# A change to a kernel

A Trainium2 kernel in Tile for eight cores. Each change is traced through the code before it is run; then its result is given, and at the end why.

## The inputs

From the reference program:

~~~python
kernel_name = 'mk_cond_seq_d4_seqx_r8_976508'
~~~

The reference program's inputs, by name, type and shape, before any split over the cores:

~~~text
x: bfloat16 [16, 128, 128]
cond_256: bfloat16 [16, 32]
fside_BxS_0: bfloat16 [16, 128]
L0_cond_norm_w: bfloat16 [128, 32]
L0_cond_up_w: bfloat16 [1024, 128]
L0_cond_down_w: bfloat16 [128, 512]
L1_cond_W_t1: bfloat16 [128, 32]
L1_cond_b_t1: bfloat16 [128]
L1_cond_W_t2: bfloat16 [128, 128]
L1_cond_b_t2: bfloat16 [128]
L1_cond_W_c: bfloat16 [768, 128]
L1_cond_b_c: bfloat16 [768]
L1_cond_W_qkv: bfloat16 [384, 128]
L1_cond_b_qkv: bfloat16 [384]
L1_cond_W_o: bfloat16 [128, 128]
L1_cond_b_o: bfloat16 [128]
L1_cond_W_f1: bfloat16 [512, 128]
L1_cond_b_f1: bfloat16 [512]
L1_cond_W_f2: bfloat16 [128, 512]
L1_cond_b_f2: bfloat16 [128]
L2_cond_weight: bfloat16 [128]
L2_cond_bias: bfloat16 [128]
L2_cond_lin_w: bfloat16 [128, 32]
L2_cond_lin_b: bfloat16 [128]
L3_cond_Wd: bfloat16 [128, 128]
L3_cond_bd: bfloat16 [128]
L3_cond_Wu: bfloat16 [128, 128]
L3_cond_bu: bfloat16 [128]
L3_cond_Wdd: bfloat16 [16384, 32]
L3_cond_bdd: bfloat16 [16384]
L3_cond_Wdu: bfloat16 [16384, 32]
L3_cond_bdu: bfloat16 [16384]
~~~

## The kernel

This version passes the check below. Lines that stand in the diff are not repeated here, as marked.

~~~python
import math
from concourse import bass, mybir
_N_CORES = 8
F32 = mybir.dt.float32
BF = mybir.dt.bfloat16
F16 = mybir.dt.float16
ALU = mybir.AluOpType
ACT = mybir.ActivationFunctionType
AX = mybir.AxisListType
CORES = ("core_a", "core_b", "hbm")
GROUPS = [list(range(8))]
RND = 1536.0
def input_shard_spec():
    return {
        "x": (CORES, None, None),
        "fside_BxS_0": (CORES, None),
        "L3_cond_Wdd": (CORES, None),
        "L3_cond_bdd": (CORES,),
        "L3_cond_Wdu": (CORES, None),
        "L3_cond_bdu": (CORES,),
        "L3_cond_Wd": (CORES, None),
        "L3_cond_Wu": (CORES, None),
    }
def kernel(tc, ins, outs):
    nc = tc.nc
    ins = {k: v[tuple(slice(None) for _ in v.shape)] for k, v in ins.items()}
    out = outs[0][:, :, :]
    V, S, G, T = nc.vector, nc.scalar, nc.gpsimd, nc.tensor
    with (
        tc.sbuf_pool(name="w", bufs=1) as wp,
        tc.sbuf_pool(name="a", bufs=2) as ap,
        tc.psum_pool(name="ps", bufs=8) as pp,
    ):
# ... lines 34 to 110 stand in the diff
        xTp = ps(BF)
        for i in range(2):
            T.transpose(xTp[:, i * 128:(i + 1) * 128], xin[:, i], idb[:])
# ... lines 114 to 128 stand in the diff
        xlT = wp.tile([128, 2, 128], BF, name="xlT")
        for i in range(2):
            V.tensor_scalar(out=xsT[:, i], in0=xTp[:, i * 128:(i + 1) * 128], scalar1=scl[:, i:i + 1],
                            scalar2=None, op0=ALU.mult)
            V.scalar_tensor_tensor(out=xlT[:, i], in0=xTp[:, i * 128:(i + 1) * 128], scalar=scl[:, i:i + 1],
                                   in1=xsT[:, i], op0=ALU.mult, op1=ALU.subtract)
        def transposed(dst, srcs, ident, eng, dt=BF):
            p = ps(dt)
# ... lines 137 to 149 stand in the diff
        T.matmul(wsp[:, 0:1], lhsT=ones[:], rhs=wab[:], start=True, stop=True)
        wmean = wp.tile([128, 1], F32, name="wmean")
# ... lines 152 to 163 stand in the diff
        for b in range(4):
            T.transpose(tp[:, b * 128:(b + 1) * 128], w2v[:, b], idh[:])
        V.tensor_scalar(out=tern[:], in0=tp[:, 0:512], scalar1=-RND, scalar2=None, op0=ALU.add)
        x1 = []
        for i in range(2):
            gp = ps()
            T.matmul(gp[:], lhsT=xsT[:, i], rhs=upT[:, 1], start=True, stop=False)
            T.matmul(gp[:], lhsT=xlT[:, i], rhs=upT[:, 1], start=False, stop=True)
            vp = ps()
            T.matmul(vp[:], lhsT=xsT[:, i], rhs=upT[:, 0], start=True, stop=False)
            T.matmul(vp[:], lhsT=xlT[:, i], rhs=upT[:, 0], start=False, stop=True)
# ... lines 175 to 193 stand in the diff
            qT = ap.tile([128, 512], BF, name="qT")
            V.tensor_scalar(out=qT[:], in0=qp[:, 0:512], scalar1=-RND, scalar2=None, op0=ALU.add)
            yp = ps()
            for b in range(4):
                sl = slice(b * 128, (b + 1) * 128)
                T.matmul(yp[:, 0:128], lhsT=qT[:, sl], rhs=tern[:, sl], start=b == 0, stop=b == 3)
# ... lines 200 to 233 stand in the diff
        V.scalar_tensor_tensor(out=t2[:], in0=t2p[:, 0:2], scalar=0.5, in1=ce[:], op0=ALU.mult, op1=ALU.add)
        t2s = wp.tile([128, 2], BF, name="t2s")
        silu2(t2s[:], t2[:])
        cp = ps()
        for j in range(6):
            T.matmul(cp[:, 2 * j:2 * j + 2], lhsT=wcT[:, j * 128:(j + 1) * 128], rhs=t2s[:], start=True, stop=True)
# ... lines 240 to 272 stand in the diff
        hTp = ps(BF)
        T.transpose(hTp[:, 0:128], hrow[:], idb[:])
        hb = wp.tile([128, 2, 16], F32, name="hb")
        for m in range(2):
            V.tensor_scalar(out=hb[:, m], in0=hTp[:, 32 * m:32 * m + 16], scalar1=0.1, scalar2=None, op0=ALU.mult)
            V.tensor_tensor(out=hb[:, m], in0=hTp[:, 64 + 32 * m:80 + 32 * m], in1=hb[:, m], op=ALU.add)
        snd = wp.tile([128, 8, 2, 2, 16], BF, name="snd")
# ... lines 280 to 286 stand in the diff
                         rhs=cblk[:].rearrange("p a b -> p (a b)"), start=True, stop=True)
            for b2 in range(2):
                V.scalar_tensor_tensor(
# ... lines 290 to 303 stand in the diff
            mv = ap.tile([128, 2], F32, name="mv")
            V.bn_aggr(out=mv[:], in_=st[:])
            ve = ap.tile([128, 1], F32, name="ve")
            V.tensor_scalar(out=ve[:], in0=mv[:, 1:2], scalar1=eps_, scalar2=None, op0=ALU.add)
            r = ap.tile([128, 1], F32, name="r")
            G.tensor_tensor(out=r[:], in0=ve[:], in1=nhalf[:, 0:1], op=ALU.pow)
            xn = ap.tile([128, 128], BF, name="xn")
            V.tensor_scalar(out=xn[:], in0=xx, scalar1=mv[:, 0:1], scalar2=r[:], op0=ALU.subtract, op1=ALU.mult)
# ... lines 312 to 322 stand in the diff
            tp_ = ln(x1[i][:], i, 1e-5)
            hT = ap.tile([128, 128], BF, name="hT")
            V.tensor_scalar(out=hT[:], in0=tp_[:, 0:128], scalar1=cc[:, 0, i:i + 1], scalar2=cc[:, 1, i:i + 1],
                            op0=ALU.mult, op1=ALU.add)
            qk = ps()
            T.matmul(qk[:, 0:128], lhsT=qkvT[:, 0:128], rhs=hT[:], start=True, stop=True)
# ... lines 329 to 341 stand in the diff
            for c in range(4):
                sp = ps()
                r0 = slice(32 * c, 32 * c + 32)
                for g_ in range(4):
                    T.matmul(sp[:, g_ * 128:(g_ + 1) * 128], lhsT=qm[r0, g_], rhs=kT[r0, :], start=True, stop=True)
                with nc.allow_low_precision("row max in bf16"):
                    V.tensor_reduce(nm[:, 32 * c:32 * c + 4], sp[:].rearrange("p (g k) -> p g k", g=4), AX.X, ALU.max, negate=True)
            mp = ps(BF)
            T.transpose(mp[:, 0:128], nm[:], idb[:])
            nmT = ap.tile([128, 128], BF, name="nmT")
            V.tensor_copy(nmT[:], mp[:, 0:128])
            ex = ap.tile([128, 16, 128], BF, name="ex")
            for c in range(4):
                sp = ps()
                r0 = slice(32 * c, 32 * c + 32)
                T.matmul(sp[:], lhsT=kT[r0, :], rhs=qm[r0].rearrange("p g q -> p (g q)"), start=True, stop=False, skip_group_check=True)
                for g_ in range(4):
                    hh = 32 * c + g_
                    T.matmul(sp[:, g_ * 128:(g_ + 1) * 128], lhsT=idb[r0, hh:hh + 1].to_broadcast([32, 128]),
                             rhs=nmT[r0, :], start=False, stop=True, skip_group_check=True)
                S.activation(out=ex[:, 4 * c:4 * c + 4].rearrange("p g q -> p (g q)"), in_=sp[:], func=ACT.Exp, scale=isq)
            op_ = ps()
            for hh in range(16):
                T.matmul(op_[:, hh * 9:(hh + 1) * 9], lhsT=ex[:, hh], rhs=va[:, hh], start=True, stop=True)
            ov = op_[:, 0:144].rearrange("p (h e) -> p h e", h=16)
            rd = ap.tile([128, 16], F32, name="rd")
            V.reciprocal(rd[:].unsqueeze(2), ov[:, :, 8:9])
            on = ap.tile([128, 16, 8], BF, name="on")
            V.tensor_tensor(out=on[:], in0=ov[:, :, 0:8], in1=rd[:].unsqueeze(2).to_broadcast([128, 16, 8]), op=ALU.mult)
            otp = ps(BF)
            T.transpose(otp[:, 0:128], on[:].rearrange("p h e -> p (h e)"), idb[:])
            oT = ap.tile([128, 128], BF, name="oT")
            V.tensor_copy(oT[:], otp[:, 0:128])
            pp_ = ps()
            T.matmul(pp_[:, 0:128], lhsT=onb[:], rhs=bo[i][:], start=True, stop=False)
            T.matmul(pp_[:, 0:128], lhsT=oT[:], rhs=woT[i][:], start=False, stop=True)
# ... lines 378 to 385 stand in the diff
                            op0=ALU.mult, op1=ALU.add)
            fp = ps()
            bv4 = bf1[:].rearrange("o (p b) -> o b p", b=4)
            for b in range(4):
                sl = slice(b * 128, (b + 1) * 128)
                T.matmul(fp[:, sl], lhsT=bv4[:, b], rhs=onb[0:1, :], start=True, stop=False)
                T.matmul(fp[:, sl], lhsT=f1T[:, sl], rhs=hT[:], start=False, stop=True)
            gT = ap.tile([128, 512], BF, name="gT")
            S.activation(out=gT[:], in_=fp[:], func=ACT.Gelu_apprx_tanh)
            yp = ps()
            T.matmul(yp[:, 0:128], lhsT=onb[:], rhs=bf2[i][:], start=True, stop=False)
            for b in range(4):
                sl = slice(b * 128, (b + 1) * 128)
                T.matmul(yp[:, 0:128], lhsT=gT[:, sl], rhs=f2T[i][:, sl], start=False, stop=b == 3)
            x3 = ap.tile([128, 128], F32, name="x3")
            V.tensor_tensor(out=x3[:], in0=yp[:, 0:128], in1=x2[i][:], op=ALU.add)
# ... lines 402 to 420 stand in the diff
~~~

## The check

Each version is built for the chip and then run in the instruction-level simulator with its race detector on. The run must end, and the outputs must be finite and agree with the reference within bounds. A version can fail by a data race, a semaphore race, a deadlock, NaN or inf, wrong values, a read of memory that it has not written, or a refusal by the build. The simulator fills memory that was never written with NaN and refuses most reads of bytes that still belong to an earlier tile. Tile gives a tile its slot at its first write; tiles of one tag take their slots in the order in which the code first writes them, while other ready work may be reordered; a deadlock over slots is found when the kernel is built. The race detector takes semaphore waits and drains, with what follows from them, as order. Queue order serves between TensorE's matmuls and transposes, except in the row-tile case below; on another engine it does not order a compute instruction's write after an earlier compute instruction's read, whatever the distance. It also counts as data races, when nothing orders them, two engines on one PSUM bank and 32-partition quadrant, reads included; two matmuls from different row tiles of one tiling mode into one bank and quadrant; and two Pool instructions in which different Q7 cores both read or both write the same 16 partitions, the cores being counted from each operand's start partition. A wait on an engine's compute instruction covers its earlier compute instructions. Most reads of SBUF or PSUM bytes last written under another tensor's name are refused, padding included.

## Change 1, to the kernel above

~~~diff
--- before.py
+++ after.py
@@ -34,77 +34,84 @@
         def ps(dt=F32):
             return pp.tile([128, 512 if dt == F32 else 1024], dt, tag="ps", name="ps")
         pid = V.partition_id()
-        xin = wp.tile([128, 2, 128], BF, name="xin")
-        nc.sync.dma_start(out=xin[:], in_=ins["x"].rearrange("b t d -> t b d"))
-        cnd = wp.tile([16, 4, 32], BF, name="cnd")
-        nc.scalar.dma_start(
-            out=cnd[:], in_=ins["cond_256"].unsqueeze(1).to_broadcast([16, 4, 32])
-        )
+        def load(eng, shape, name, src):
+            t = wp.tile(shape, BF, name=name)
+            eng.dma_start(out=t[:], in_=src)
+            return t
+        I = ins
+        xin = load(nc.sync, [128, 2, 128], "xin", I["x"].rearrange("b t d -> t b d"))
+        cnd = load(nc.scalar, [16, 4, 32], "cnd", I["cond_256"].unsqueeze(1).to_broadcast([16, 4, 32]))
         s3 = wp.tile([128, 3, 32], BF, name="s3")
-        nc.scalar.dma_start(out=s3[:, 0, :], in_=ins["L0_cond_norm_w"])
+        nc.scalar.dma_start(out=s3[:, 0, :], in_=I["L0_cond_norm_w"])
         upw = wp.tile([128, 2, 4, 128], BF, name="upw")
-        up = ins["L0_cond_up_w"].rearrange("(s p b) d -> p s b d", s=2, p=128)
+        up = I["L0_cond_up_w"].rearrange("(s p b) d -> p s b d", s=2, p=128)
         nc.sync.dma_start(out=upw[:, 1], in_=up[:, 1])
         nc.sync.dma_start(out=upw[:, 0], in_=up[:, 0])
-        dnw = wp.tile([128, 512], BF, name="dnw")
-        nc.sync.dma_start(out=dnw[:], in_=ins["L0_cond_down_w"])
-        nc.scalar.dma_start(out=s3[:, 1, :], in_=ins["L1_cond_W_t1"])
-        nc.scalar.dma_start(out=s3[:, 2, :], in_=ins["L2_cond_lin_w"])
-        rows = wp.tile([32, 128], BF, name="rows")
-        V.memset(rows[:], 0.0)
-        rl = [("L1_cond_b_t1", 0, 1), ("L1_cond_b_t2", 1, 1), ("L1_cond_b_c", 2, 6),
-              ("L1_cond_b_qkv", 8, 3), ("L1_cond_b_o", 11, 1), ("L1_cond_b_f2", 12, 1),
-              ("L2_cond_weight", 13, 1), ("L2_cond_bias", 14, 1), ("L2_cond_lin_b", 15, 1),
-              ("L3_cond_bd", 16, 1), ("L3_cond_bu", 17, 1)]
-        wt2 = wp.tile([128, 128], BF, name="wt2")
-        G.dma_start(out=wt2[:], in_=ins["L1_cond_W_t2"])
-        for nm, r, n in rl:
-            G.dma_start(out=rows[r:r + n, :], in_=ins[nm].rearrange("(j d) -> j d", j=n))
-        G.dma_start(out=rows[18:20, :], in_=ins["fside_BxS_0"])
-        wc = wp.tile([128, 6, 128], BF, name="wc")
-        nc.sync.dma_start(out=wc[:], in_=ins["L1_cond_W_c"].rearrange("(j p) d -> p j d", p=128))
-        wqkv = wp.tile([128, 3, 128], BF, name="wqkv")
-        nc.sync.dma_start(out=wqkv[:], in_=ins["L1_cond_W_qkv"].rearrange("(j p) d -> p j d", p=128))
-        wo = wp.tile([128, 128], BF, name="wo")
-        nc.sync.dma_start(out=wo[:], in_=ins["L1_cond_W_o"])
-        bvb = wp.tile([128, 128], BF, name="bvb")
-        nc.sync.dma_start(out=bvb[:], in_=ins["L1_cond_b_qkv"][256:384].partition_broadcast(128))
-        wf1 = wp.tile([128, 4, 128], BF, name="wf1")
-        nc.sync.dma_start(out=wf1[:], in_=ins["L1_cond_W_f1"].rearrange("(p b) d -> p b d", p=128))
-        bf1 = wp.tile([1, 512], BF, name="bf1")
-        nc.sync.dma_start(out=bf1[:], in_=ins["L1_cond_b_f1"].unsqueeze(0))
-        wf2 = wp.tile([128, 512], BF, name="wf2")
-        nc.sync.dma_start(out=wf2[:], in_=ins["L1_cond_W_f2"])
-        hw = wp.tile([128, 2, 16, 32], BF, name="hw")
-        nc.sync.dma_start(out=hw[:, 0], in_=ins["L3_cond_Wdd"].rearrange("(l p) h -> p l h", p=128))
-        nc.sync.dma_start(out=hw[:, 1], in_=ins["L3_cond_Wdu"].rearrange("(l p) h -> p l h", p=128))
-        hrow = wp.tile([128, 128], BF, name="hrow")
-        nc.sync.dma_start(out=hrow[0:16, :], in_=ins["L3_cond_bdd"].rearrange("(l p) -> l p", p=128))
-        nc.sync.dma_start(out=hrow[32:48, :], in_=ins["L3_cond_bdu"].rearrange("(l p) -> l p", p=128))
-        nc.sync.dma_start(out=hrow[64:80, :], in_=ins["L3_cond_Wd"])
-        nc.sync.dma_start(out=hrow[96:112, :], in_=ins["L3_cond_Wu"])
+        dnw = load(nc.sync, [128, 512], "dnw", I["L0_cond_down_w"])
+        nc.scalar.dma_start(out=s3[:, 1, :], in_=I["L1_cond_W_t1"])
+        nc.scalar.dma_start(out=s3[:, 2, :], in_=I["L2_cond_lin_w"])
+        S.preload_act_table(ACT.Gelu)
         idb = wp.tile([128, 128], BF, name="idb")
         G.memset(idb[:], 0.0)
         G.affine_select(out=idb[:], in_=idb[:], compare_op=ALU.not_equal, fill=1.0, base=0,
                         pattern=[[-1, 128]], channel_multiplier=1)
-        idh = wp.tile([128, 128], F16, name="idh")
-        V.tensor_copy(idh[:], idb[:])
+        rowsA = wp.tile([16, 128], BF, name="rowsA")
+        rowsB = wp.tile([16, 128], BF, name="rowsB")
+        V.memset(rowsA[:], 0.0)
+        V.memset(rowsB[:], 0.0)
+        def rows(eng, t, nm, r, n):
+            src = I[nm] if nm == "fside_BxS_0" else I[nm].rearrange("(j d) -> j d", j=n)
+            eng.dma_start(out=t[r:r + n, :], in_=src)
+        rows(G, rowsA, "L1_cond_b_t1", 0, 1)
+        wt2 = load(G, [128, 128], "wt2", I["L1_cond_W_t2"])
+        rows(G, rowsA, "L1_cond_b_t2", 1, 1)
+        rows(G, rowsA, "fside_BxS_0", 9, 2)
+        rows(G, rowsA, "L1_cond_b_c", 2, 6)
+        rows(G, rowsA, "L2_cond_lin_b", 8, 1)
+        rows(nc.sync, rowsB, "L1_cond_b_qkv", 0, 3)
+        wc = load(nc.sync, [128, 6, 128], "wc", I["L1_cond_W_c"].rearrange("(p j) d -> p j d", p=128))
+        wqkv = load(nc.sync, [128, 3, 128], "wqkv", I["L1_cond_W_qkv"].rearrange("(p j) d -> p j d", p=128))
+        rows(G, rowsB, "L1_cond_b_o", 3, 1)
+        rows(G, rowsB, "L1_cond_b_f2", 4, 1)
+        rows(G, rowsB, "L2_cond_weight", 5, 1)
+        rows(G, rowsB, "L2_cond_bias", 6, 1)
+        rows(G, rowsB, "L3_cond_bd", 7, 1)
+        rows(G, rowsB, "L3_cond_bu", 8, 1)
+        bvb = load(nc.sync, [128, 128], "bvb", I["L1_cond_b_qkv"][256:384].partition_broadcast(128))
+        wo = load(nc.sync, [128, 128], "wo", I["L1_cond_W_o"])
+        hrow = wp.tile([128, 128], BF, name="hrow")
+        V.memset(hrow[:], 0.0)
+        nc.sync.dma_start(out=hrow[0:16, :], in_=I["L3_cond_bdd"].rearrange("(l p) -> l p", p=128))
+        nc.sync.dma_start(out=hrow[32:48, :], in_=I["L3_cond_bdu"].rearrange("(l p) -> l p", p=128))
+        nc.sync.dma_start(out=hrow[64:80, :], in_=I["L3_cond_Wd"])
+        nc.sync.dma_start(out=hrow[96:112, :], in_=I["L3_cond_Wu"])
+        hw = wp.tile([128, 2, 16, 32], BF, name="hw")
+        nc.sync.dma_start(out=hw[:, 0], in_=I["L3_cond_Wdd"].rearrange("(l p) h -> p l h", p=128))
+        nc.sync.dma_start(out=hw[:, 1], in_=I["L3_cond_Wdu"].rearrange("(l p) h -> p l h", p=128))
+        wf1 = load(nc.sync, [128, 4, 128], "wf1", I["L1_cond_W_f1"].rearrange("(p b) d -> p b d", p=128))
+        bf1 = load(nc.sync, [1, 512], "bf1", I["L1_cond_b_f1"].unsqueeze(0))
+        wf2 = load(nc.sync, [128, 512], "wf2", I["L1_cond_W_f2"])
+        nhalf = wp.tile([128, 2], F32, name="nhalf")
+        V.memset(nhalf[:], -0.5)
         ones = wp.tile([128, 128], F32, name="ones")
         V.memset(ones[:], 1.0)
         onb = wp.tile([128, 128], BF, name="onb")
         V.memset(onb[:], 1.0)
-        hmask = wp.tile([128, 4], BF, name="hmask")
-        with nc.allow_low_precision("0/1 masks"):
-            V.tensor_reduce(hmask[:], idb[:].rearrange("p (c g e) -> p g c e", c=4, g=4), AX.XY, ALU.add)
-            bmask = wp.tile([128, 4], BF, name="bmask")
-            V.tensor_reduce(bmask[:], idb[:].rearrange("p (n h) -> p n h", n=4), AX.X, ALU.add)
+        nms = []
+        for i in range(2):
+            t = wp.tile([128, 128], BF, name=f"nm{i}")
+            V.memset(t[:], 0.0)
+            nms.append(t)
+        vas = []
+        for i in range(2):
+            t = wp.tile([128, 16, 9], BF, name=f"va{i}")
+            V.memset(t[:], 1.0)
+            vas.append(t)
         ssq = wp.tile([128, 2], F32, name="ssq")
         for i in range(2):
             sq = ap.tile([128, 128], F32, name="sq")
             V.tensor_tensor_reduce(out=sq[:], in0=xin[:, i], in1=xin[:, i], scale=1.0, scalar=0.0,
                                    op0=ALU.mult, op1=ALU.add, accum_out=ssq[:, i:i + 1])
-        nhalf = wp.tile([128, 2], F32, name="nhalf")
-        V.memset(nhalf[:], -0.5)
         V.tensor_scalar(out=ssq[:], in0=ssq[:], scalar1=1.0 / 128, scalar2=1e-6, op0=ALU.mult, op1=ALU.add)
         rms = wp.tile([128, 2], F32, name="rms")
         G.tensor_tensor(out=rms[:], in0=ssq[:], in1=nhalf[:], op=ALU.pow)
@@ -114,15 +121,13 @@
         cTp = ps(BF)
         T.transpose(cTp[:, 0:16], cnd[:].rearrange("p a b -> p (a b)"), idb[0:16, 0:16])
         cTq = ps(BF)
-        T.transpose(cTq[0:96, 0:128], s3[:].rearrange("p a b -> p (a b)"), idb[:])
-        cT = wp.tile([128, 16], BF, name="cT")
-        V.tensor_copy(cT[:], cTp[:, 0:16])
+        T.transpose(cTq[0:32, 0:128], s3[:, 0, :], idb[:])
         cown = wp.tile([128, 2], BF, name="cown")
         V.tensor_copy(cown[:], cTp[:, bass.ds(pid * 2, 2)])
-        s3T = wp.tile([96, 128], BF, name="s3T")
-        V.tensor_copy(s3T[:], cTq[0:96, 0:128])
+        nT = wp.tile([32, 128], BF, name="nT")
+        V.tensor_copy(nT[:], cTq[0:32, 0:128])
         scp = ps()
-        T.matmul(scp[:, 0:2], lhsT=s3T[0:32, :], rhs=cown[0:32, :], start=True, stop=True)
+        T.matmul(scp[:, 0:2], lhsT=nT[:], rhs=cown[0:32, :], start=True, stop=True)
         scl = wp.tile([128, 2], F32, name="scl")
         V.tensor_scalar(out=scl[:], in0=scp[:, 0:2], scalar1=1.0, scalar2=None, op0=ALU.add)
         xsT = wp.tile([128, 2, 128], BF, name="xsT")
@@ -137,13 +142,18 @@
             n = len(srcs)
             for k, s in enumerate(srcs):
                 T.transpose(p[:, k * 128:(k + 1) * 128], s, ident)
+            src = p[:, 0:n * 128].rearrange("p (n q) -> p n q", n=n)
             if eng is S:
-                S.copy(dst, p[:, 0:n * 128])
+                S.copy(dst, src)
             else:
-                eng.tensor_copy(dst, p[:, 0:n * 128])
+                eng.tensor_copy(dst, src)
+        def blocks(t, n):
+            return t.rearrange("p (n q) -> p n q", n=n)
         upT = wp.tile([128, 2, 512], BF, name="upT")
-        transposed(upT[:, 1], [upw[:, 1, b] for b in range(4)], idb[:], S)
-        transposed(upT[:, 0], [upw[:, 0, b] for b in range(4)], idb[:], V)
+        transposed(blocks(upT[:, 1], 4), [upw[:, 1, b] for b in range(4)], idb[:], S)
+        transposed(blocks(upT[:, 0], 4), [upw[:, 0, b] for b in range(4)], idb[:], V)
+        idh = wp.tile([128, 128], F16, name="idh")
+        V.tensor_copy(idh[:], idb[:])
         wab = wp.tile([128, 1], F32, name="wab")
         V.tensor_reduce(wab[:], dnw[:], AX.X, ALU.add, apply_absolute_value=True)
         wsp = ps()
@@ -152,12 +162,15 @@
         V.tensor_scalar(out=wmean[:], in0=wsp[:, 0:1], scalar1=1.0 / 65536, scalar2=1e-5, op0=ALU.mult, op1=ALU.max)
         wsc = wp.tile([128, 1], F32, name="wsc")
         V.reciprocal(wsc[:], wmean[:])
-        wm127 = wp.tile([128, 1], F32, name="wm127")
-        V.tensor_scalar(out=wm127[:], in0=wmean[:], scalar1=1.0 / 127, scalar2=None, op0=ALU.mult)
+        rw = wp.tile([128, 2], F32, name="rw")
+        V.tensor_scalar(out=rw[:], in0=rms[:], scalar1=wmean[:], scalar2=None, op0=ALU.mult)
+        flo = wp.tile([128, 2], F32, name="flo")
+        V.reciprocal(flo[:], rms[:])
+        V.tensor_scalar(out=flo[:], in0=flo[:], scalar1=1e-5 / 127, scalar2=None, op0=ALU.mult)
         w1 = wp.tile([128, 512], F32, name="w1")
-        G.tensor_scalar(out=w1[:], in0=dnw[:], scalar1=wsc[:], scalar2=1.0, op0=ALU.mult, op1=ALU.min)
+        V.tensor_scalar(out=w1[:], in0=dnw[:], scalar1=wsc[:], scalar2=1.0, op0=ALU.mult, op1=ALU.min)
         w2 = wp.tile([128, 512], F16, name="w2")
-        G.tensor_scalar(out=w2[:], in0=w1[:], scalar1=-1.0, scalar2=RND, op0=ALU.max, op1=ALU.add)
+        V.tensor_scalar(out=w2[:], in0=w1[:], scalar1=-1.0, scalar2=RND, op0=ALU.max, op1=ALU.add)
         tern = wp.tile([128, 512], BF, name="tern")
         tp = ps(F16)
         w2v = w2[:].rearrange("d (p b) -> d b p", b=4)
@@ -175,19 +188,17 @@
             g = ap.tile([128, 512], F32, name="g")
             S.activation(out=g[:], in_=gp[:], func=ACT.Gelu, scale=rms[:, i:i + 1])
             h = ap.tile([128, 512], F32, name="h")
+            am = ap.tile([128, 1], F32, name="am")
             V.tensor_tensor(out=h[:], in0=vp[:], in1=g[:], op=ALU.mult)
-            am = ap.tile([128, 1], F32, name="am")
             V.tensor_reduce(am[:], h[:], AX.X, ALU.max, apply_absolute_value=True)
             amc = ap.tile([128, 1], F32, name="amc")
-            V.tensor_scalar(out=amc[:], in0=am[:], scalar1=rms[:, i:i + 1], scalar2=1e-5, op0=ALU.mult, op1=ALU.max)
+            V.tensor_scalar(out=amc[:], in0=am[:], scalar1=1.0 / 127, scalar2=flo[:, i:i + 1], op0=ALU.mult, op1=ALU.max)
             rc = ap.tile([128, 1], F32, name="rc")
             V.reciprocal(rc[:], amc[:])
-            sq_ = ap.tile([128, 1], F32, name="sq_")
-            V.tensor_scalar(out=sq_[:], in0=rc[:], scalar1=rms[:, i:i + 1], scalar2=127.0, op0=ALU.mult, op1=ALU.mult)
+            q16 = ap.tile([128, 512], F16, name="q16")
+            V.tensor_scalar(out=q16[:], in0=h[:], scalar1=rc[:], scalar2=RND, op0=ALU.mult, op1=ALU.add)
             deq = ap.tile([128, 1], F32, name="deq")
-            V.tensor_scalar(out=deq[:], in0=amc[:], scalar1=wm127[:], scalar2=None, op0=ALU.mult)
-            q16 = ap.tile([128, 512], F16, name="q16")
-            V.tensor_scalar(out=q16[:], in0=h[:], scalar1=sq_[:], scalar2=RND, op0=ALU.mult, op1=ALU.add)
+            V.tensor_scalar(out=deq[:], in0=amc[:], scalar1=rw[:, i:i + 1], scalar2=None, op0=ALU.mult)
             qp = ps(F16)
             for b in range(4):
                 T.transpose(qp[:, b * 128:(b + 1) * 128], q16[:, b * 128:(b + 1) * 128], idh[:])
@@ -200,34 +211,41 @@
             xx = ap.tile([128, 128], F32, name="x1")
             V.scalar_tensor_tensor(out=xx[:], in0=yp[:, 0:128], scalar=deq[:], in1=xin[:, i], op0=ALU.mult, op1=ALU.add)
             x1.append(xx)
-        rTp = ps(BF)
-        T.transpose(rTp[:, 0:32], rows[:], idb[0:32, 0:32])
-        col = wp.tile([128, 32], F32, name="col")
-        V.tensor_copy(col[:], rTp[:, 0:32])
+        hmask = wp.tile([128, 4], BF, name="hmask")
+        bmask = wp.tile([128, 4], BF, name="bmask")
+        with nc.allow_low_precision("0/1 masks"):
+            V.tensor_reduce(hmask[:], idb[:].rearrange("p (c g e) -> p g c e", c=4, g=4), AX.XY, ALU.add)
+            V.tensor_reduce(bmask[:], idb[:].rearrange("p (n h) -> p n h", n=4), AX.X, ALU.add)
+        cT = wp.tile([128, 16], BF, name="cT")
+        V.tensor_copy(cT[:], cTp[:, 0:16])
+        wTq = ps(BF)
+        T.transpose(wTq[0:64, 0:128], s3[:, 1:3].rearrange("p a b -> p (a b)"), idb[:])
+        s3T = wp.tile([64, 128], BF, name="s3T")
+        V.tensor_copy(s3T[:], wTq[0:64, 0:128])
+        rAp = ps(BF)
+        T.transpose(rAp[:, 0:16], rowsA[:], idb[0:16, 0:16])
+        col = wp.tile([128, 16], F32, name="col")
+        V.tensor_copy(col[:], rAp[:, 0:16])
         wt2T = wp.tile([128, 128], BF, name="wt2T")
-        transposed(wt2T[:], [wt2[:]], idb[:], V)
+        transposed(blocks(wt2T[:], 1), [wt2[:]], idb[:], V)
         wcT = wp.tile([128, 768], BF, name="wcT")
-        transposed(wcT[:], [wc[:, j] for j in range(6)], idb[:], V)
-        qkvT = wp.tile([128, 384], BF, name="qkvT")
-        transposed(qkvT[:], [wqkv[:, j] for j in range(3)], idb[:], S)
-        f1T = wp.tile([128, 512], BF, name="f1T")
-        transposed(f1T[:], [wf1[:, j] for j in range(4)], idb[:], S)
+        transposed(wcT[:].rearrange("d (p b) -> d b p", b=6), [wc[:, j] for j in range(6)], idb[:], V)
         def silu2(dst, src):
             th = ap.tile([128, 2], F32, name="th")
             S.activation(out=th[:], in_=src, func=ACT.Tanh, scale=0.5)
             V.scalar_tensor_tensor(out=dst, in0=th[:], scalar=1.0, in1=src, op0=ALU.add, op1=ALU.mult)
         t1p = ps()
-        T.matmul(t1p[:, 0:2], lhsT=s3T[32:64, :], rhs=cown[32:64, :], start=True, stop=True)
+        T.matmul(t1p[:, 0:2], lhsT=s3T[0:32, :], rhs=cown[0:32, :], start=True, stop=True)
         tap = ps()
-        T.matmul(tap[:, 0:2], lhsT=s3T[64:96, :], rhs=cown[64:96, :], start=True, stop=True)
+        T.matmul(tap[:, 0:2], lhsT=s3T[32:64, :], rhs=cown[32:64, :], start=True, stop=True)
         t1 = wp.tile([128, 2], F32, name="t1")
         V.tensor_scalar(out=t1[:], in0=t1p[:, 0:2], scalar1=col[:, 0:1], scalar2=None, op0=ALU.add)
         tar = wp.tile([128, 2], F32, name="tar")
-        S.activation(out=tar[:], in_=tap[:, 0:2], func=ACT.Tanh, bias=col[:, 15:16])
+        S.activation(out=tar[:], in_=tap[:, 0:2], func=ACT.Tanh, bias=col[:, 8:9])
         t1s = wp.tile([128, 2], BF, name="t1s")
         silu2(t1s[:], t1[:])
         ce = wp.tile([128, 2], F32, name="ce")
-        V.tensor_scalar(out=ce[:], in0=col[:, 18:20], scalar1=col[:, 1:2], scalar2=None, op0=ALU.add)
+        V.tensor_scalar(out=ce[:], in0=col[:, 9:11], scalar1=col[:, 1:2], scalar2=None, op0=ALU.add)
         t2p = ps()
         T.matmul(t2p[:, 0:2], lhsT=wt2T[:], rhs=t1s[:], start=True, stop=True)
         t2 = wp.tile([128, 2], F32, name="t2")
@@ -240,33 +258,41 @@
         cc = wp.tile([128, 6, 2], F32, name="cc")
         V.scalar_tensor_tensor(out=cc[:], in0=cp[:, 0:12].rearrange("p (j b) -> p j b", b=2), scalar=0.5,
                                in1=col[:, 2:8].unsqueeze(2).to_broadcast([128, 6, 2]), op0=ALU.mult, op1=ALU.add)
+        rBp = ps(BF)
+        T.transpose(rBp[:, 0:16], rowsB[:], idb[0:16, 0:16])
+        colB = wp.tile([128, 16], F32, name="colB")
+        V.tensor_copy(colB[:], rBp[:, 0:16])
+        qkvT = wp.tile([128, 384], BF, name="qkvT")
+        transposed(qkvT[:].rearrange("d (p b) -> d b p", b=3), [wqkv[:, j] for j in range(3)], idb[:], S)
         w2c = wp.tile([128, 1], F32, name="w2c")
-        V.tensor_scalar(out=w2c[:], in0=col[:, 13:14], scalar1=col[:, 13:14], scalar2=None, op0=ALU.mult)
+        V.tensor_scalar(out=w2c[:], in0=colB[:, 5:6], scalar1=colB[:, 5:6], scalar2=None, op0=ALU.mult)
         c2 = wp.tile([128, 2], F32, name="c2")
-        V.tensor_scalar(out=c2[:], in0=tar[:], scalar1=col[:, 14:15], scalar2=col[:, 13:14], op0=ALU.add, op1=ALU.mult)
-        V.tensor_scalar(out=c2[:], in0=c2[:], scalar1=col[:, 14:15], scalar2=None, op0=ALU.add)
+        V.tensor_scalar(out=c2[:], in0=tar[:], scalar1=colB[:, 6:7], scalar2=colB[:, 5:6], op0=ALU.add, op1=ALU.mult)
+        V.tensor_scalar(out=c2[:], in0=c2[:], scalar1=colB[:, 6:7], scalar2=None, op0=ALU.add)
         woT, f2T, bo, bf2 = [], [], [], []
         for i in range(2):
             a1, a2 = cc[:, 4, i:i + 1], cc[:, 5, i:i + 1]
             ws_ = ap.tile([128, 128], BF, name="ws_")
             V.tensor_scalar(out=ws_[:], in0=wo[:], scalar1=a1, scalar2=None, op0=ALU.mult)
             t = wp.tile([128, 128], BF, name=f"woT{i}")
-            transposed(t[:], [ws_[:]], idb[:], V)
+            transposed(blocks(t[:], 1), [ws_[:]], idb[:], V)
             woT.append(t)
             fs_ = ap.tile([128, 512], BF, name="fs_")
             V.tensor_scalar(out=fs_[:], in0=wf2[:], scalar1=a2, scalar2=None, op0=ALU.mult)
             t = wp.tile([128, 512], BF, name=f"f2T{i}")
             fv = fs_[:].rearrange("d (p b) -> d b p", b=4)
-            transposed(t[:], [fv[:, b] for b in range(4)], idb[:], S)
+            transposed(blocks(t[:], 4), [fv[:, b] for b in range(4)], idb[:], S)
             f2T.append(t)
             t = wp.tile([128, 128], BF, name=f"bo{i}")
-            V.tensor_scalar(out=t[:], in0=idb[:], scalar1=a1, scalar2=col[:, 11:12], op0=ALU.mult, op1=ALU.mult)
+            V.tensor_scalar(out=t[:], in0=idb[:], scalar1=a1, scalar2=colB[:, 3:4], op0=ALU.mult, op1=ALU.mult)
             bo.append(t)
             t = wp.tile([128, 128], BF, name=f"bf2_{i}")
-            V.tensor_scalar(out=t[:], in0=idb[:], scalar1=a2, scalar2=col[:, 12:13], op0=ALU.mult, op1=ALU.mult)
+            V.tensor_scalar(out=t[:], in0=idb[:], scalar1=a2, scalar2=colB[:, 4:5], op0=ALU.mult, op1=ALU.mult)
             bf2.append(t)
         bu = wp.tile([128, 128], BF, name="bu")
-        V.tensor_scalar(out=bu[:], in0=idb[:], scalar1=col[:, 17:18], scalar2=None, op0=ALU.mult)
+        V.tensor_scalar(out=bu[:], in0=idb[:], scalar1=colB[:, 8:9], scalar2=None, op0=ALU.mult)
+        f1T = wp.tile([128, 512], BF, name="f1T")
+        transposed(blocks(f1T[:], 4), [wf1[:, j] for j in range(4)], idb[:], S)
         cblk = wp.tile([128, 4, 16], BF, name="cblk")
         V.tensor_tensor(out=cblk[:], in0=cT[:].unsqueeze(1).to_broadcast([128, 4, 16]),
                         in1=bmask[:].unsqueeze(2).to_broadcast([128, 4, 16]), op=ALU.mult)
@@ -280,7 +306,7 @@
         rcv = wp.tile([128, 8, 2, 2, 16], BF, name="rcv")
         hwT = wp.tile([128, 2, 512], BF, name="hwT")
         for m in range(2):
-            transposed(hwT[:, m], [hw[:, m, 4 * k:4 * k + 4].rearrange("p a b -> p (a b)") for k in range(4)], idb[:], S)
+            transposed(blocks(hwT[:, m], 4), [hw[:, m, 4 * k:4 * k + 4].rearrange("p a b -> p (a b)") for k in range(4)], idb[:], S)
             hp = ps()
             for k in range(4):
                 T.matmul(hp[:, k * 64:(k + 1) * 64], lhsT=hwT[:, m, k * 128:(k + 1) * 128],
@@ -290,14 +316,6 @@
                     out=snd[:, :, m, b2, :],
                     in0=hp[:, 0:256].rearrange("p (l s b) -> p b s l", l=16, s=8)[:, b2],
                     scalar=0.1, in1=hb[:, m].unsqueeze(1).to_broadcast([128, 8, 16]), op0=ALU.mult, op1=ALU.add)
-        with tc.collective(replica_groups=GROUPS, shared_outs=[rcv[:].rearrange("p s m b l -> p s (m b l)")], sems=1) as cx:
-            inc = cx.remote_dma_broadcast_einops(
-                rcv[:].rearrange("p s m b l -> p s (m b l)"), snd[:].rearrange("p s m b l -> p s (m b l)"),
-                remote_sem=cx.sems[0], rearrange="R P S F -> S P R F")
-            cx.wait_inc(cx.sems[0], inc, acquire=[rcv[:].rearrange("p s m b l -> p s (m b l)")])
-        hyp = wp.tile([128, 2, 2, 128], BF, name="hyp")
-        for m in range(2):
-            G.tensor_copy(hyp[:, m].rearrange("p b (s l) -> p s b l", s=8), rcv[:, :, m])
         def ln(xx, i, eps_):
             st = ap.tile([128, 6], F32, name="st")
             V.bn_stats(out=st[:], in_=xx)
@@ -312,11 +330,6 @@
             tp_ = ps(BF)
             T.transpose(tp_[:, 0:128], xn[:], idb[:])
             return tp_
-        nms = []
-        for i in range(2):
-            t = wp.tile([128, 128], BF, name=f"nm{i}")
-            G.memset(t[:], 0.0)
-            nms.append(t)
         isq = 1.0 / math.sqrt(8.0)
         x2 = []
         for i in range(2):
@@ -329,13 +342,12 @@
             T.matmul(qk[:, 128:256], lhsT=qkvT[:, 128:256], rhs=hT[:], start=True, stop=True)
             T.matmul(qk[:, 256:384], lhsT=hT[:], rhs=qkvT[:, 256:384], start=True, stop=True)
             kT = ap.tile([128, 128], BF, name="kT")
-            S.activation(out=kT[:], in_=qk[:, 128:256], func=ACT.Identity, bias=col[:, 9:10])
+            S.activation(out=kT[:], in_=qk[:, 128:256], func=ACT.Identity, bias=colB[:, 1:2])
             qm = ap.tile([128, 4, 128], BF, name="qm")
             V.scalar_tensor_tensor(out=qm[:], in0=qk[:, 0:128].unsqueeze(1).to_broadcast([128, 4, 128]),
-                                   scalar=col[:, 8:9], in1=hmask[:].unsqueeze(2).to_broadcast([128, 4, 128]),
+                                   scalar=colB[:, 0:1], in1=hmask[:].unsqueeze(2).to_broadcast([128, 4, 128]),
                                    op0=ALU.add, op1=ALU.mult)
-            va = ap.tile([128, 16, 9], BF, name="va")
-            G.memset(va[:], 1.0)
+            va = vas[i]
             V.tensor_tensor(out=va[:, :, 0:8], in0=qk[:, 256:384].rearrange("p (h e) -> p h e", h=16),
                             in1=bvb[:].rearrange("p (h e) -> p h e", h=16), op=ALU.add)
             nm = nms[i]
@@ -378,8 +390,12 @@
             t = ap.tile([128, 128], F32, name="x2")
             V.tensor_tensor(out=t[:], in0=pp_[:, 0:128], in1=x1[i][:], op=ALU.add)
             x2.append(t)
-        res = wp.tile([128, 2, 128], BF, name="res")
-        for i in range(2):
+        with tc.collective(replica_groups=GROUPS, shared_outs=[rcv[:].rearrange("p s m b l -> p s (m b l)")], sems=1) as cx:
+            inc = cx.remote_dma_broadcast_einops(
+                rcv[:].rearrange("p s m b l -> p s (m b l)"), snd[:].rearrange("p s m b l -> p s (m b l)"),
+                remote_sem=cx.sems[0], rearrange="R P S F -> S P R F")
+            cx.wait_inc(cx.sems[0], inc, acquire=[rcv[:].rearrange("p s m b l -> p s (m b l)")])
+        def ffn(i):
             tp_ = ln(x2[i][:], i, 1e-5)
             hT = ap.tile([128, 128], BF, name="hT2")
             V.tensor_scalar(out=hT[:], in0=tp_[:, 0:128], scalar1=cc[:, 2, i:i + 1], scalar2=cc[:, 3, i:i + 1],
@@ -402,19 +418,27 @@
             tp_ = ln(x3[:], i, 1e-5)
             x4T = ap.tile([128, 128], BF, name="x4T")
             V.tensor_scalar(out=x4T[:], in0=tp_[:, 0:128], scalar1=w2c[:], scalar2=c2[:, i:i + 1], op0=ALU.mult, op1=ALU.add)
+            return x4T
+        def l3(i, x4T):
             dp = ps()
-            T.matmul(dp[:, 0:128], lhsT=hyp[:, 0, i], rhs=x4T[:], start=True, stop=True)
+            T.matmul(dp[:, 0:128], lhsT=rcv[:, :, 0, i], rhs=x4T[:], start=True, stop=True)
             dT = ap.tile([128, 128], BF, name="dT")
-            V.tensor_scalar(out=dT[:], in0=dp[:, 0:128], scalar1=col[:, 16:17], scalar2=0.0, op0=ALU.add, op1=ALU.max)
+            V.tensor_scalar(out=dT[:], in0=dp[:, 0:128], scalar1=colB[:, 7:8], scalar2=0.0, op0=ALU.add, op1=ALU.max)
             fo = ps()
-            T.matmul(fo[:, 0:128], lhsT=onb[:], rhs=bu[:], start=True, stop=False)
-            T.matmul(fo[:, 0:128], lhsT=x4T[:], rhs=idb[:], start=False, stop=False)
-            T.matmul(fo[:, 0:128], lhsT=dT[:], rhs=hyp[:, 1, i], start=False, stop=True)
-            V.tensor_copy(res[:, i], fo[:, 0:128])
-        allr = wp.tile([128, 8, 256], BF, name="allr")
-        with tc.collective(replica_groups=GROUPS, shared_outs=[allr[:]], sems=1) as cx:
-            inc = cx.remote_dma_broadcast_einops(
-                allr[:], res[:].rearrange("p b d -> p (b d)"), remote_sem=cx.sems[0], repeat="R p f -> S p R f")
-            cx.wait_inc(cx.sems[0], inc, acquire=[allr[:]])
-        ov_ = out.rearrange("b t d -> t b d")
-        nc.sync.dma_start(out=ov_, in_=allr[:].rearrange("p r (b d) -> p (r b) d", b=2))
+            xv = x4T[:].rearrange("d (p e) -> d e p", e=2)
+            dv = dT[:].rearrange("d (p e) -> d e p", e=2)
+            for e in range(2):
+                o = fo[0:64, e * 128:(e + 1) * 128]
+                T.matmul(o, lhsT=onb[:, 0:64], rhs=bu[:], start=True, stop=False)
+                T.matmul(o, lhsT=xv[:, e], rhs=idb[:], start=False, stop=False)
+                T.matmul(o, lhsT=dv[:, e], rhs=rcv[:, :, 1, i], start=False, stop=True)
+            res = wp.tile([64, 256], BF, name=f"res{i}")
+            V.tensor_copy(res[:], fo[0:64, 0:256])
+            allr = wp.tile([64, 8, 256], BF, name=f"allr{i}")
+            with tc.collective(replica_groups=GROUPS, shared_outs=[allr[:]], sems=1) as cx:
+                inc = cx.remote_dma_broadcast_einops(allr[:], res[:], remote_sem=cx.sems[0], repeat="R p f -> S p R f")
+                cx.wait_inc(cx.sems[0], inc, acquire=[allr[:]])
+            nc.sync.dma_start(out=out.rearrange("(r b) (p e) d -> b p r (e d)", b=2, e=2)[i], in_=allr[:])
+        x4 = [ffn(0), ffn(1)]
+        l3(0, x4[0])
+        l3(1, x4[1])
~~~

### Trace

1. Hunks in order.
- Loads: `load`, `rows` helpers; `rows` tile split into `rowsA`, `rowsB` [16,128]; `wc`, `wqkv` use "(p j) d"; `hrow` gains a memset; `preload_act_table` added; `nms`, `vas` hoisted, memset on VectorE.
- Conditioning: only s3 block 0 is transposed into `nT`; the `cT` copy leaves this place.
- `transposed`: 3-D source and destination; `blocks`; `idh` moved.
- Quantization: `rw`, `flo` replace `wm127`; w1 and w2 go from Pool to VectorE; `amc`, `q16`, `deq` rewritten.
- After x1: masks, `cT`, `wTq`, `s3T` [64,128], `col` from rowsA.
- After cc: `colB`, `qkvT`; later `f1T`.
- Collective on `rcv` moved after the x2 loop; `hyp` removed.
- Tail: `ffn`, `l3`; `fo` uses 64 partitions; `res{i}`, `allr{i}` [64,...], two gathers, two output DMAs.

2. Row indices. rowsA: b_t1 at 0, b_t2 at 1, b_c at 2..7, lin_b at 8, fside at 9..10. Readers: `col[:, 0:1]`, `col[:, 1:2]`, `col[:, 2:8]`, `bias=col[:, 8:9]`, `col[:, 9:11]`; all match. rowsB: qkv 0..2, b_o 3, b_f2 4, weight 5, bias 6, bd 7, bu 8. Readers: q bias `colB[:, 0:1]`, k bias 1:2, bo 3:4, bf2 4:5, w2c 5:6, c2 6:7 then 5:6, relu 7:8, bu 8:9. Rows 11..15 and 9..15 are zeroed by the memsets before the transposes, so nothing unwritten is read.

3. Does a helper make tiles share a slot? `load` names its variable `t` each time in a pool with bufs=1. The kept lines `t = wp.tile([128, 128], BF, name=f"woT{i}")` keep two such tiles live in a list through the x2 loop, which a shared single slot could not allow; the given name therefore separates them. Each load passes a distinct name.

4. Does the new weight layout keep its columns? wc[p,j] = W[6p+j]. Transposed block j puts W[6p+j] at column p, and the destination view "d (p b) -> d b p" with b=6 writes it to wcT column 6p+j. For p=0, j=0: column 0; p=64, j=3: row 387 to column 387; p=127, j=5: 767 to 767. qkvT with b=3: p=127, j=2 gives 383. The source view is [128,n,128], the same shape as the destination. Six BF blocks use 768 of 1024 columns, one bank. wf1 keeps its old block order through `blocks`, matching `bv4`.

5. Conditioning partitions. s3[:,0,:] is [128,32], its transpose [32,128], and `lhsT=nT[:]` meets `cown[0:32, :]`. s3[:,1:3] becomes 64 rows: W_t1 at 0..31 with cown[0:32], lin_w at 32..63 with cown[32:64]. Start partitions agree in each pair, and cnd holds four equal copies. The second uses another row tile, but `t1p` and `tap` are separate PSUM tiles, hence separate banks.

6. Slot question: cTp is now read by `V.tensor_copy(cT[:], cTp[:, 0:16])` only after the x1 loop. Tiles first written from xTp on: xTp 1, cTp 2, cTq 3, scp 4, two upT tiles 5 and 6, wsp 7, tp 8, gp 9, vp 10, qp 11, yp 12. With 8 slots, can vp or a later one wait for cTp while the copy waits behind it? The copy needs only the cTp transpose and a private slot for `cT`; it depends on none of tiles 9 to 16. Being ready, it may be placed earlier. No cycle closes.

7. Quantization arithmetic. Old factor: 127·rms/max(am·rms,1e-5) = 127/max(am,1e-5/rms). New amc = max(am/127, 1e-5/(127·rms)), and rc is its reciprocal: equal. Old deq = max(am·rms,1e-5)·wmean/127; new amc·rms·wmean: equal. `flo` is written before loop entry; each scalar operand is F32, [128,1]. w1 and w2 on VectorE read and write SBUF with legal operands.

8. Attention tiles. `vas[i]` holds 1.0 throughout, columns 0:8 are overwritten, and column 8 stays 1.0 for the denominator. Each batch has its own tile, as do nm0 and nm1, so no reuse hazard arises. hmask, bmask and cT are written before cblk and qm read them.

9. Collective moved. snd is complete after the m loop; rcv's first readers are in `l3`, after `wait_inc` with `acquire` on rcv. Removing hyp removes a Pool copy hyp[p,m,b,16s+l] = rcv[p,s,m,b,l]. The replacement `lhsT=rcv[:, :, 0, i]` is [128,8,16], with steps 64 and 1: index (s,l) becomes column 16s+l, the same order, 128 columns. `rhs=rcv[:, :, 1, i]` likewise. Is a two-dimensional free pattern legal? The Trainium skill's SBUF page describes an operand as a start address with step and count pairs after the partition, so the chip can express it. Whether the builder insists on equal ranks for rhs and `o` is not visible.

10. fo groups. `o` is fo[0:64, 0:128], then fo[0:64, 128:256]. The e=1 `start=True` clears written-bits over the bank in quadrants 0 and 1. Would that hurt e=0? Only if it were issued before e=0's final matmul, which waits for dT, while the e=1 bias matmul is ready early. Both write one tensor in one bank; Tile's bank tracking keeps queue order for two TensorE instructions there, and the PSUM page says matmul writes land in issue order. So e=0 has finished its sum, and clearing bits leaves data intact. All three operands use 128 rows, so there is one row tile.

11. Output indices. xv[:,e] takes tokens 2p+e, so fo row p, columns 128e+d is token 2p+e. res is fully written, 64 by 256. allr{i}[p,r,128e+d] goes to `out.rearrange("(r b) (p e) d -> b p r (e d)"...)[i]`, batch 2r+i, token 2p+e. For p=0, e=0: token 0; p=31, e=1: 63; p=63, e=1: 127. (e d) merges, since e steps 128. The i=0 and i=1 DMAs write disjoint batches.

12. Tail lifetimes. x4T has bufs=2 and two live tiles, and is not allocated again. dp and fo are evacuated in each l3, and ffn's tiles drain without rcv. Both gathers have their own shared tile and semaphore; each output DMA follows its acquire.

13. Added instructions. `preload_act_table` has no data operand in the printed call; the Trainium skill does not say whether the builder accepts this name. The hoisted memsets write separate tiles.

14. Weighing. No numeric, ordering or slot fault was followed to an end. The riskiest access is TensorE's direct read of rcv, closed by `cx.wait_inc(cx.sems[0], inc, acquire=[rcv[:]...` ahead of it; a builder refusal over 3-D matmul operands or the preload call is the main remainder. Forecast: it should pass.

Verdict before the run: it passes the check (chance of passing: 80 in 100).

### Result

The version was refused by the build.

~~~text
AssertionError: matmul: the stationary operand (lhsT) lowers to [[512, 128], [64, 8], [1, 16]], which must be a [K, M] pattern with exactly one free dimension (got 3 dims including the partition dim); slice or rearrange lhsT so its free dims merge (the compiler back end: "RHS AP can only have one free dimension")
~~~

## Trying a fix

The message refuses a stationary operand with three dims, [[512, 128], [64, 8], [1, 16]]: 128 partitions of a 512-element row, then 8 senders 64 apart, then 16 adjacent values. Change 1 dropped `hyp`, whose Pool copy had packed these columns, and set `lhsT=rcv[:, :, 0, i]` on a `[128, 8, 2, 2, 16]` tile. Sixteen steps of 1 do not reach the next sender at 64, so no view merges them. A repair must give column 16s+l one step. Storing each sender's 64 values as (l, m, b) puts it at 64s+4l+2m+b = 4(16s+l)+2m+b, a step of 4 for all 128 columns. Declaring `rcv` as `[128, 128, 2, 2]` makes the existing `lhsT` and `rhs` slices two-dimensional. `snd` must take the same order. This keeps the direct read, where restoring `hyp` would undo it.

~~~diff
--- before.py
+++ after.py
@@ -303,6 +303,6 @@
             V.tensor_scalar(out=hb[:, m], in0=hTp[:, 32 * m:32 * m + 16], scalar1=0.1, scalar2=None, op0=ALU.mult)
             V.tensor_tensor(out=hb[:, m], in0=hTp[:, 64 + 32 * m:80 + 32 * m], in1=hb[:, m], op=ALU.add)
-        snd = wp.tile([128, 8, 2, 2, 16], BF, name="snd")
-        rcv = wp.tile([128, 8, 2, 2, 16], BF, name="rcv")
+        snd = wp.tile([128, 8, 16, 2, 2], BF, name="snd")
+        rcv = wp.tile([128, 128, 2, 2], BF, name="rcv")
         hwT = wp.tile([128, 2, 512], BF, name="hwT")
         for m in range(2):
@@ -314,5 +314,5 @@
             for b2 in range(2):
                 V.scalar_tensor_tensor(
-                    out=snd[:, :, m, b2, :],
+                    out=snd[:, :, :, m, b2],
                     in0=hp[:, 0:256].rearrange("p (l s b) -> p b s l", l=16, s=8)[:, b2],
                     scalar=0.1, in1=hb[:, m].unsqueeze(1).to_broadcast([128, 8, 16]), op0=ALU.mult, op1=ALU.add)
@@ -391,9 +391,9 @@
             V.tensor_tensor(out=t[:], in0=pp_[:, 0:128], in1=x1[i][:], op=ALU.add)
             x2.append(t)
-        with tc.collective(replica_groups=GROUPS, shared_outs=[rcv[:].rearrange("p s m b l -> p s (m b l)")], sems=1) as cx:
+        with tc.collective(replica_groups=GROUPS, shared_outs=[rcv[:].rearrange("p (s l) m b -> p s (l m b)", s=8)], sems=1) as cx:
             inc = cx.remote_dma_broadcast_einops(
-                rcv[:].rearrange("p s m b l -> p s (m b l)"), snd[:].rearrange("p s m b l -> p s (m b l)"),
+                rcv[:].rearrange("p (s l) m b -> p s (l m b)", s=8), snd[:].rearrange("p s l m b -> p s (l m b)"),
                 remote_sem=cx.sems[0], rearrange="R P S F -> S P R F")
-            cx.wait_inc(cx.sems[0], inc, acquire=[rcv[:].rearrange("p s m b l -> p s (m b l)")])
+            cx.wait_inc(cx.sems[0], inc, acquire=[rcv[:].rearrange("p (s l) m b -> p s (l m b)", s=8)])
         def ffn(i):
             tp_ = ln(x2[i][:], i, 1e-5)
~~~

Both reads of `rcv` become [128, 128] with one free step of 4, which meets the quoted rule. The gather still moves 8 contiguous runs of 64 elements per partition, and the four writes per destination fill `snd` completely. The message comes from `l3`, so earlier calls were accepted, but the `fo` groups, the 64-partition gathers, the output view and slot allocation have not yet been tested. Those are the main remaining risk; the layout itself adds little. Chance of passing: 84 in 100.

The patched version passed the check.

The pass confirms that one free step of 4 is accepted for `lhsT` and that `snd`, the gather and `rcv` agree in the new order. It was not run on a chip. The patch cures the fault for the check and keeps the direct read, giving up adjacent columns in `snd` and in both `rcv` operands. A packing copy for `lhsT` alone is another place to mend.

## Why change 1 failed

The deciding rule comes from the build's message: the stationary operand takes exactly one free dimension. The Trainium skill's SBUF page describes operands in general as step and count pairs in a 4-D layout; the build, which quotes the compiler back end, is narrower for `lhsT`. Before the change, the `G.tensor_copy` into `hyp` protected this place, since `hyp[:, 0, i]` was 128 contiguous elements.

On a chip. The build refuses this version, so no program exists and nothing reaches a chip.

The trace in hindsight. Step 9 reached the right line and found "steps 64 and 1" and the column order 16s+l, both correct, then concluded from the general operand layout that "the chip can express it". That does not carry over to `lhsT`, for which the message allows one free dimension. It never asked about `lhsT` separately; the question it left open concerned the ranks of `rhs` and `o`.

The printed code gave a hint: the old kernel spent a Pool copy to make `hyp` contiguous. The new strided stationary operand `xv[:, e]` is different: step 2, count 64, one free dim.

Step 14 named "a builder refusal over 3-D matmul operands" as part of the remainder but still forecast a pass. Its other doubt, the `preload_act_table` call, stands unchanged in the patched version, which passes.

To carry over. When a change hands a multi-dimensional slice to a matmul as `lhsT`, for example by dropping a repacking copy, write out its step and count pairs and check that the free dims merge into one; do not judge the stationary side by what operands in general may use.
